# A change to a kernel

A Trainium2 kernel in raw Bass. Each change is traced through the code before it is run; then its result is given, and at the end why.

## The inputs

From the reference program:

~~~python
kernel_name = 'mk_gnn_ffn_d1_gnn_r16_0338d9'
~~~

The reference program's inputs, by name, type and shape:

~~~text
x: float32 [625, 768]
src: int32 [20000]
dst: int32 [20000]
L0_gnn_W1: float32 [768, 1024]
L0_gnn_a_src1: float32 [4, 256]
L0_gnn_a_dst1: float32 [4, 256]
L0_gnn_b1: float32 [1024]
L0_gnn_g1: float32 [1024]
L0_gnn_be1: float32 [1024]
L0_gnn_Wr1: float32 [768, 1024]
L0_gnn_br1: float32 [1024]
L0_gnn_W2: float32 [1024, 768]
L0_gnn_a_src2: float32 [1, 768]
L0_gnn_a_dst2: float32 [1, 768]
L0_gnn_b2: float32 [768]
L0_gnn_g2: float32 [768]
L0_gnn_be2: float32 [768]
L0_gnn_Wr2: float32 [1024, 768]
L0_gnn_br2: float32 [768]
L0_ffn_ln1_g: float32 [768]
L0_ffn_ln1_b: float32 [768]
L0_ffn_ln2_g: float32 [768]
L0_ffn_ln2_b: float32 [768]
L0_ffn_Wq: float32 [12, 768, 64]
L0_ffn_Wk: float32 [12, 768, 64]
L0_ffn_Wv: float32 [12, 768, 64]
L0_ffn_Wp: float32 [768, 768]
L0_ffn_bp: float32 [768]
L0_ffn_Wg: float32 [768, 8]
L0_ffn_W1: float32 [8, 768, 3072]
L0_ffn_b1: float32 [8, 3072]
L0_ffn_W2: float32 [8, 3072, 768]
L0_ffn_b2: float32 [8, 768]
~~~

## The kernel

This version passes the check below. Parts that the changes do not touch are left out, as marked.

~~~python
from contextlib import ExitStack
import concourse.bass as bass
from concourse import mybir
F32, F16, I32, U32 = mybir.dt.float32, mybir.dt.float16, mybir.dt.int32, mybir.dt.uint32
ACT = mybir.ActivationFunctionType
ALU = mybir.AluOpType
AX_X = mybir.AxisListType.X
BIG = 1e30
BANK = 512
SLOT = 2 * BANK
SLOTS = 4
def item_plan(T, HEADS, FH, FC):
    plan = [(("edges",), "D"), (("bounds",), "D")]
    plan += [(("x0T", t), "AD"[t % 2]) for t in range(T)]
    for t in range(T):
        plan += [(("xl1", t), "A"), (("count", t), "D")]
    for layer, heads in ((1, HEADS), (2, 1)):
        if layer == 2:
            for t in range(T + 1):
                if t < T:
                    plan.append((("h1T", t), "D"))
                if t >= 1:
# ... lines 23 to 60 left out
def gnn_moe_kernel(nc, x, src, dst, g_W1, g_as1, g_ad1, g_b1, g_g1, g_be1, g_Wr1, g_br1, g_W2, g_as2, g_ad2,
                   g_b2, g_g2, g_be2, g_Wr2, g_br2, ln1_g, ln1_b, ln2_g, ln2_b, Wq, Wk, Wv, Wp, bp, Wg,
                   W1, b1, W2, b2, out):
    N, D = x.shape
    NE = src.shape[0]
    P = 125
    T = N // P
    HEADS, HID = g_as1.shape
    HC = HEADS * HID
    FH, _, HS = Wq.shape
    E, _, DF = W1.shape
    KD, KH = D // 128, HC // 128
    FC = FH * HS // 128
    G, J = 40, NE // (40 * P)
    assert T * P == N and G * J * P == NE and FC * 128 == FH * HS and HS == 64
    SCALE = float(D) ** -0.5
    EPS = 1e-5
    PP, NP = P + 1, N + 1
    C, CW = 6, DF // 6
    CK = CW // 128
    assert CW == BANK and C % 2 == 0
    BR = 128
    NB = T + E - 1
# ... lines 84 to 89 left out
    hs_dram = nc.dram_tensor("sorted_tokens", [(NB + 2) * BR, D], F32, kind="Internal").ap()
    ts_dram = nc.dram_tensor("sorted_totals", [(NB + 2) * BR, D], F32, kind="Internal").ap()
    is_dram = nc.dram_tensor("sorted_ids", [(NB + 2) * BR, 1], I32, kind="Internal").ap()
    NOWHERE = 1 << 20
    with ExitStack() as ctx:
        def sem(name):
            return ctx.enter_context(nc.semaphore(name))
        SW = 6144
        area = ctx.enter_context(nc.sbuf_tensor("area", [128, 6 * SW], F32))
        TW, XW, CWD = KH * (N + 1), T * D, T * N
        low = ctx.enter_context(nc.sbuf_tensor("low", [128, TW + 2 * XW + CWD], F32))
        psum = ctx.enter_context(nc.psum_tensor("psum", [128, SLOTS * SLOT], F32))
        def A(slot, at, n, parts=128):
            return area[0:parts, slot * SW + at:slot * SW + at + n]
        def v3(ap, a):
            return ap.rearrange("p (a b) -> p a b", a=a)
        T_ = low[:, 0:TW]
        X_ = low[0:P, TW:TW + XW]
        S_ = low[0:P, TW + XW:TW + 2 * XW]
        C_ = low[0:P, TW + 2 * XW:TW + 2 * XW + CWD]
# ... lines 110 to 117 left out
        def parts(slot, n):
            return [A(slot, q * n // 2, n // 2).bitcast(F16) for q in range(2)]
        SCALE_UP = 64.0
# ... lines 121 to 123 left out
        AHEAD_G = 4
# ... lines 125 to 146 left out
        QW, KW = T * PP // 2, FC * NP // 2
# ... lines 148 to 150 left out
        QT = [[v3(q_places[2 * h + part].bitcast(F16), T) for part in range(2)] for h in range(FH)]
        KT = [v3(A(3, part * KW, KW).bitcast(F16), FC) for part in range(2)]
        Vt = [v3(A(2, part * T * D // 2, T * D // 2, P).bitcast(F16), T) for part in range(2)]
        O = v3(A(0, 0, T * D, P), T)
# ... lines 155 to 158 left out
        ROWS = 5
# ... lines 160 to 169 left out
        RING = 6
        raw = [low[:, at + q * W1W:at + (q + 1) * W1W] for at in (TW, TW + 2 * XW, TW + XW) for q in range(2)]
        assert W1W == W2W and 2 * W1W + D <= XW and 2 * W1W <= CWD
        y_o = low[:, TW + 2 * W1W:TW + 2 * W1W + D]
        xt = T_[:, 0:D]
        turned = v3(xt, KD)
        at_t = [D]
        def carve(n):
            at_t[0] += n
            assert at_t[0] <= 4400
            return T_[:, at_t[0] - n:at_t[0]]
# ... lines 181 to 184 left out
        UNITS = [(w, c, q) for s in range(1, C + 2) for w, c in ((1, s - 1), (2, s - 2)) if 0 <= c < C
                 for q in range(2)]
        U = len(UNITS)
        unit_of = {key: u for u, key in enumerate(UNITS)}
        assert U % RING == 0
        def unit_parts(u):
            w, c, q = UNITS[u]
            n = (KD if w == 1 else CK) // 2
            return [part[:, q * n:(q + 1) * n, :] for part in (w1_s if w == 1 else w2_s)[c]]
        def raw_view(u):
            return v3(raw[u % RING], (KD if UNITS[u][0] == 1 else CK) // 2)
        smalls = ctx.enter_context(nc.sbuf_tensor("smalls", [128, 528], F32))
        carved = [0]
        def small(parts, *shape, dt=F32):
            n = 1
            for k in shape:
                n *= k
            v = smalls[0:parts, carved[0]:carved[0] + n]
            carved[0] += n
            assert carved[0] <= 528
            if dt is not F32:
                v = v.bitcast(dt)
            return v3(v, shape[0]) if len(shape) == 2 else v
# ... lines 208 to 217 left out
        ids = small(128, 1, dt=U32)
        tab = small(1, 4, NB, dt=I32)
        nblocks = small(1, 1, dt=I32)
        at3 = 4096 + 2 * N + 4 * J * G
        g_i, mm_s, v_b = A(3, at3, 2, G), A(3, at3 + 2, 2, G), A(3, at3 + 4, 2 * T, G)
        first_node, touches = A(3, at3 + 14, T, G), A(3, at3 + 19, T, G)
        vm, rr, ri = A(3, at3 + 24, 1, 2 * T), A(3, at3 + 25, 2 * T, 1), A(3, at3 + 35, 2 * T, 1).bitcast(I32)
        nowhere = A(3, at3 + 45, NB + 2).bitcast(I32)
        assert at3 + 45 + NB + 2 <= SW
        at2 = [5120]
        def scratch(parts, *shape):
            n = shape[0] * (shape[1] if len(shape) == 2 else 1)
            v = A(2, at2[0], n, parts)
            at2[0] += n
            assert at2[0] <= SW
            return v3(v, shape[0]) if len(shape) == 2 else v
# ... lines 234 to 236 left out
        nblk, nblk_sum, start, active, active_sum, order, base8, junk8 = (scratch(P, E) for _ in range(8))
        block_no, match, prod, tab_f = scratch(1, NB), scratch(1, NB, E), scratch(1, NB, E), scratch(1, 4, NB)
        before = A(3, 2 * KW + N + D, PP // 2, P).bitcast(F16)[:, 0:P]
        ones16 = scratch(P, PP // 2).bitcast(F16)[:, 0:P]
# ... lines 241 to 250 left out
        act_emptied, dve_emptied = sem("act_emptied"), sem("dve_emptied")
# ... lines 252 to 264 left out
        summed = sem("summed")
# ... lines 266 to 277 left out
        turned_ok = sem("turned_ok")
        xt_in, xt_used, xtT, ht_ok = sem("xt_in"), sem("xt_used"), sem("xtT"), sem("ht_ok")
        hid_mm, hid_cp, hid_tr, hid_relu, hid_used = (sem(n) for n in ("hid_mm", "hid_cp", "hid_tr", "hid_relu", "hid_used"))
        hidhi_ok = sem("hidhi_ok")
        y_cp, y_out, rest_in = sem("y_cp"), sem("y_out"), sem("rest_in")
        tokens_drained, go = sem("tokens_drained"), sem("go")
        ids_scattered, totals_scattered = sem("ids_scattered"), sem("totals_scattered")
        sel_ok = sem("sel_ok")
        def place(name, n=SLOT, parts=128):
            s = item[name] % SLOTS
            return psum[0:parts, s * SLOT:s * SLOT + n]
        def free(pe, name):
            if item[name] >= SLOTS:
                who, n = emptied[item[name] - SLOTS]
                pe.wait_ge(act_emptied if who == "A" else dve_emptied, n)
        def done(eng, name):
            eng.wait_ge(made, item[name] + 1)
        def was_emptied(eng, name):
            who, n = emptied[item[name]]
            eng.wait_ge(act_emptied if who == "A" else dve_emptied, n)
        def tview(name, k, n, parts=128):
            return v3(place(name, k * 128, parts), k)[:, :, 0:n]
        def bcast(row, parts):
            return bass.AP(tensor=row.tensor, offset=row.offset, ap=[[0, parts], [1, row.shape[0]]])
        def spread(ap, shape, keep):
            steps = [[0, shape[1]], [0, shape[2]]]
            steps[keep - 1] = [1, shape[keep]]
            return bass.AP(tensor=ap.tensor, offset=ap.offset, ap=[[ap.ap[0][0], shape[0]], *steps])
        PARTS = ((0, 0), (0, 1), (1, 0))
        POOL_UNITS = [u for u in range(U) if u % 3 == 2]
        def wait_split(eng, a, u, back_=0):
            mine = POOL_UNITS if u in POOL_UNITS else [k for k in range(U) if k not in POOL_UNITS]
            eng.wait_ge(pool_low_ok if u in POOL_UNITS else dve_low_ok,
                        a * len(mine) + (1 + back_) * len(mine) + mine.index(u) + 1)
        def wait_chunk(eng, a, w, c):
            wait_split(eng, a, unit_of[w, c, 1])
            if (unit_of[w, c, 1] in POOL_UNITS) != (unit_of[w, c, 0] in POOL_UNITS):
                wait_split(eng, a, unit_of[w, c, 0])
        HALVES = (slice(0, 64), slice(64, 128))
        AHEAD, PER_STEP = 3, U // (C + 2)
        assert U % (C + 2) == 0
        def slice_(convert, a, b, k):
            for u in range(k * PER_STEP, (k + 1) * PER_STEP):
                convert(a, b, u)
        def expert_blocks(eng, convert, first_tokens, block_steps, block_end):
            blocks = eng.value_load(nblocks[0:1, 0:1], min_val=1, max_val=NB)
            first_tokens(0)
            for k in range(AHEAD):
                slice_(convert, 0, 0, k)
            with eng.Fori(0, blocks) as b:
                e = eng.value_load(tab[0:1, 0, bass.ds(b, 1)], min_val=0, max_val=E - 1)
                a = eng.value_load(tab[0:1, 1, bass.ds(b, 1)], min_val=0, max_val=E - 1)
                is_first = eng.value_load(tab[0:1, 2, bass.ds(b, 1)], min_val=0, max_val=1)
                new_next = eng.value_load(tab[0:1, 3, bass.ds(b, 1)], min_val=0, max_val=1)
                SPLIT = C + 2 - AHEAD
                with eng.If(is_first > 0):
                    for s_ in range(SPLIT):
                        block_steps(b, e, s_)
                        slice_(convert, a, b, s_ + AHEAD)
                with eng.Else():
                    for s_ in range(SPLIT):
                        block_steps(b, e, s_)
                with eng.If(new_next > 0):
                    for s_ in range(SPLIT, C + 2):
                        block_steps(b, e, s_)
                        slice_(convert, a + 1, b + 1, s_ - SPLIT)
                with eng.Else():
                    for s_ in range(SPLIT, C + 2):
                        block_steps(b, e, s_)
                block_end(b)
        block = ctx.enter_context(nc.Block())
        @block.sync
        def _(sp):
            sp.dma_start(edge_i[:, 0, :], src.rearrange("(g n) -> g n", g=G)).then_inc(edges_in, 16)
            sp.dma_start(edge_i[:, 1, :], dst.rearrange("(g n) -> g n", g=G)).then_inc(edges_in, 16)
            for t in range(T):
                sp.dma_start(tok[:, t, :], x[t * P:(t + 1) * P, :]).then_inc(x_in, 16)
            sp.dma_start(w1_g, g_W1.rearrange("(k p) n -> p k n", p=128)).then_inc(w1g_in, 16)
            sp.dma_start(wr1_g, g_Wr1.rearrange("(k p) n -> p k n", p=128)).then_inc(wr1g_in, 16)
            for r, a in zip(row_a, (g_as1, g_ad1)):
                sp.dma_start(r, bcast(a.rearrange("h c -> (h c)"), P)).then_inc(arows1_in, 16)
            for n, a in (("br1", g_br1), ("b1", g_b1), ("g1", g_g1), ("be1", g_be1)):
                sp.dma_start(row1[n], bcast(a, P)).then_inc(rows1_in, 16)
            for i, a in enumerate((ln1_g, ln1_b, ln2_g, ln2_b)):
                sp.dma_start(cols[:, i, :], a.rearrange("(k p) -> p k", p=128),
                             allow_slow_non_contiguous=True).then_inc(small_in, 16)
            sp.dma_start(wg_s[:, :, :], Wg.rearrange("(k p) e -> p k e", p=128)).then_inc(small_in, 16)
            done(sp, ("count", T - 1))
            sp.dma_start(v3(staged, KH), g_W2.rearrange("(k p) n -> p k n", p=128)).then_inc(w2g_in, 16)
            sp.wait_ge(g_low, 1)
            sp.dma_start(v3(staged, KH), g_Wr2.rearrange("(k p) n -> p k n", p=128)).then_inc(wr2g_in, 16)
            sp.wait_ge(epi_c, T)
            for n, a in (("br2", g_br2), ("b2", g_b2), ("g2", g_g2), ("be2", g_be2)):
                sp.dma_start(row2[n], bcast(a, P)).then_inc(rows2_in, 16)
            for r, a in zip(row_a2, (g_as2, g_ad2)):
                sp.dma_start(r, bcast(a.rearrange("h c -> (h c)"), P)).then_inc(arows2_in, 16)
            def load_heads(whole, W, signal):
                for k in range(KD):
                    sp.dma_start(v3(whole, KD)[:, k, :].rearrange("p (h s) -> p h s", h=FH),
                                 W[:, k * 128:(k + 1) * 128, :].rearrange("h p s -> p h s")).then_inc(signal, 16)
# ... lines 378 to 393 left out
            sp.wait_ge(routed, 1)
            blocks = sp.value_load(nblocks[0:1, 0:1], min_val=1, max_val=NB)
            sp.wait_ge(summed, T)
            with sp.Fori(0, blocks) as b:
                e = sp.value_load(tab[0:1, 0, bass.ds(b, 1)], min_val=0, max_val=E - 1)
                a = sp.value_load(tab[0:1, 1, bass.ds(b, 1)], min_val=0, max_val=E - 1)
                is_first = sp.value_load(tab[0:1, 2, bass.ds(b, 1)], min_val=0, max_val=1)
                with sp.If(is_first > 0):
                    for u, (w, c, q) in enumerate(UNITS):
# ... lines 403 to 408 left out
                        if w == 1:
                            half_chunk = W1[bass.ds(e, 1), q * D // 2:(q + 1) * D // 2, c * CW:(c + 1) * CW]
                        else:
                            half_chunk = W2[bass.ds(e, 1), c * CW + q * CW // 2:c * CW + (q + 1) * CW // 2, :]
                        sp.dma_start(raw_view(u), half_chunk.rearrange("a (k p) n -> p (a k) n", p=128))\
                            .then_inc(raw_in[u % RING], 16)
        @block.gpsimd
        def _(pool):
            n = [0]
            def link(ins):
                n[0] += 1
                ins.then_inc(pstep, 1)
                pool.wait_ge(pstep, n[0])
# ... lines 422 to 436 left out
            zeros = zero16.bitcast(F32)
            zsrc = bass.AP(tensor=zeros.tensor, offset=zeros.offset, ap=[[zeros.ap[0][0], 128], [0, NB + 2], [1, 256]])
            for rows in (hs_dram, ts_dram):
                for c in range(0, D, 256):
                    pool.dma_start(rows.rearrange("(q p) n -> p q n", p=BR)[:, :, c:c + 256],
                                   zsrc).then_inc(padded, 16)
            link(pool.iota(token_id, pattern=[[P, T]], base=0, channel_multiplier=1))
            link(pool.memset(ids, NOWHERE))
            link(pool.memset(nowhere, NOWHERE))
            pool.dma_start(is_dram.rearrange("(p q) n -> p (q n)", p=BR), nowhere).then_inc(padded, 16)
            norms = [0]
            def inverse_root(t0, t1):
                norms[0] += 1
                pool.wait_ge(var_ok, norms[0])
                link(pool.tensor_scalar(rstd[:, t0:t1], mv[:, t0:t1, 1], EPS, None, ALU.add))
                pool.tensor_tensor(rstd[:, t0:t1], rstd[:, t0:t1], half[:, t0:t1], ALU.pow).then_inc(rstd_ok, 1)
            inverse_root(0, T)
            def split(loaded, n, whole, high_low):
                pool.wait_ge(loaded, n)
                link(pool.tensor_scalar(whole, whole, SCALE_UP, None, ALU.mult))
                link(pool.tensor_copy(high_low[0], whole))
                pool.tensor_tensor(high_low[1], whole, high_low[0], ALU.subtract).then_inc(weights_split, 1)
# ... lines 459 to 488 left out
            link(pool.memset(zero8, 0.0))
            link(pool.iota(block_no, pattern=[[1, NB]], base=0, channel_multiplier=0, allow_small_or_imprecise_dtypes=True))
            link(pool.iota(iota8, pattern=[[1, E]], base=0, channel_multiplier=0, allow_small_or_imprecise_dtypes=True))
            pool.iota(desc8, pattern=[[-1, E]], base=E, channel_multiplier=0,
                      allow_small_or_imprecise_dtypes=True).then_inc(consts, 1)
            for q in range(2):
                rows = slice(q * KD * D // 2, (q + 1) * KD * D // 2)
                split(wp_in, 32, wp_staged[q], [part[:, rows] for part in wp_parts])
            done(pool, ("OT", 0))
            pool.memset(A(2, 0, T * 64 + D), 0.0).then_inc(zeroed, 1)
            for t in range(T):
                inverse_root(t, t + 1)
            pool.wait_ge(padded, 32 * (D // 256) + 16)
            pool.wait_ge(ln_done["n2"], T)
            pool.wait_ge(routed, 1)
            for t in range(T):
                pool.indirect_dma_start(hs_dram, bass.IndirectOffsetOnAxis(ap=pos_i[:, t:t + 1], axis=0),
                                        n2[:, t, :], None).then_inc(scattered, 16)
            for t in range(T):
                pool.indirect_dma_start(is_dram, bass.IndirectOffsetOnAxis(ap=pos_i[:, t:t + 1], axis=0),
                                        token_id[:, t:t + 1], None).then_inc(ids_scattered, 16)
            was_emptied(pool, ("b2sum", T - 1))
            for t in range(T):
                pool.indirect_dma_start(ts_dram, bass.IndirectOffsetOnAxis(ap=pos_i[:, t:t + 1], axis=0),
                                        total[:, t, :], None).then_inc(totals_scattered, 16)
            pool.wait_ge(scattered, 16 * T)
            pool.wait_ge(summed, T)
            link(pool.memset(y_o, 0.0))
            def low_unit(a, u):
                high_, low_ = unit_parts(u)
                pool.wait_ge(high_ok, a * U + (u + 1))
                pool.tensor_tensor(low_, raw_view(u), high_, ALU.subtract).then_inc(pool_low_ok, 1)
            def send_rows():
                pool.indirect_dma_start(out, bass.IndirectOffsetOnAxis(ap=ids, axis=0), y_o, None,
                                        bounds_check=N - 1, oob_is_err=False).then_inc(y_out, 16)
            pool.sem_inc(pool_low_ok, len(POOL_UNITS))
            blocks = pool.value_load(nblocks[0:1, 0:1], min_val=1, max_val=NB)
            with pool.Fori(0, blocks) as b:
                a = pool.value_load(tab[0:1, 1, bass.ds(b, 1)], min_val=0, max_val=E - 1)
                is_first = pool.value_load(tab[0:1, 2, bass.ds(b, 1)], min_val=0, max_val=1)
                early = AHEAD * PER_STEP
                with pool.If(is_first > 0):
                    for u in POOL_UNITS:
                        if u < early:
                            low_unit(a, u)
                pool.wait_ge(y_cp, b + 1)
                pool.sem_inc(go, 1)
                send_rows()
                with pool.If(is_first > 0):
                    for u in POOL_UNITS:
                        if u >= early:
                            low_unit(a, u)
            blocks = pool.value_load(nblocks[0:1, 0:1], min_val=1, max_val=NB)
            pool.wait_ge(y_cp, blocks + 1)
            pool.sem_inc(go, 1)
            send_rows()
            pool.wait_ge(y_out, blocks * 16 + 16)
            pool.sem_inc(go, 1)
        @block.scalar
        def _(act):
            last = [-1]
            def emptied_by(name, ins):
                assert plan[item[name]][1] == "A" and item[name] > last[0]
                last[0] = item[name]
                ins.then_inc(act_emptied, 1)
            def copy(name, dst, src):
                done(act, name)
                emptied_by(name, act.activation(dst, src, ACT.Copy))
# ... lines 557 to 560 left out
            def no_edge(d):
                act.wait_ge(counted, d + 1)
                act.activation(absent[:, d, :], counts[:, d, :], ACT.Relu, scale=-BIG, bias=big).then_inc(absent_ok, 1)
            for d in range(T):
                lo = act.value_load(ri[0:1, 2 * d + 1:2 * d + 2], min_val=0, max_val=G - 1)
                groups = act.value_load(ri[0:1, 2 * d:2 * d + 1], min_val=1, max_val=G)
                if d:
                    done(act, ("count", d - 1))
                act.sem_inc(distance_ok[d], 1)
                act.sem_inc(src_act_ready[d], 1)
                with act.Fori(0, groups) as i:
                    act.wait_ge(src_act_ready[d], i + 1)
                    act.activation(distance[:, 0:N], iota16[:, 0:N], ACT.Abs, scale=-1.0,
                                   bias=eT[:, 0, J - 1, bass.ds(lo + i, 1)]).then_inc(distance_ok[d], 1)
                    act.wait_ge(distance_ok[d], i + 2)
                    act.sem_inc(act_turn, 1)
                    act.wait_ge(oh_used[d], i + 1)
                    act.activation(oh_src[:, bass.ds(i % AHEAD_G * (J * NP) + (J - 1) * NP, N)], distance[:, 0:N],
                                   ACT.Relu, scale=-1.0, bias=ones[0:P, 0:1]).then_inc(src_act_ready[d], 1)
                copy(("xl1", d), xl1[:, d, :], place(("xl1", d), HC, P))
# ... lines 581 to 583 left out
            def xl2_copy(t):
                done(act, ("xl2", t))
                emptied_by(("xl2", t), act.activation(xl2[:, t, :], place(("xl2", t), D, P), ACT.Copy, scale=1.0 / SCALE_UP))
            def graph_high(loaded, high_low):
                act.wait_ge(loaded, 16)
                act.activation(high_low[0], staged, ACT.Copy, scale=SCALE_UP).then_inc(g_high, 1)
            for layer, heads in ((1, HEADS), (2, 1)):
# ... lines 591 to 602 left out
                for i in range(n + 2):
                    g = before_ + i
                    def probT_copy():
                        if i >= 4:
                            done(act, ("agg", layer, i - 4))
                        copy(("probT", layer, i - 2), probT[i % 2], tview(("probT", layer, i - 2), T, P, P))
                    def source_row(h):
                        copy(("src_row", layer, h), src_row[h % 2], place(("src_row", layer, h), N, P))
                    if i < n:
# ... lines 612 to 614 left out
                        if t == 0:
                            was_emptied(act, ("src_row", layer, h))
                        if i >= 4:
                            done(act, ("probT", layer, i - 4))
# ... lines 619 to 628 left out
            def V_high(t):
                done(act, ("V", t))
                act.activation(Vt[0][:, t, :], place(("V", t), D, P), ACT.Copy, scale=1.0 / SCALE_UP).then_inc(part_high, 1)
            def weights_high(loaded, whole, high_low):
                act.wait_ge(loaded, 16 * KD)
                act.activation(high_low[0], whole, ACT.Copy, scale=SCALE_UP).then_inc(w_high, 1)
# ... lines 635 to 637 left out
            for t in range(T):
# ... lines 639 to 647 left out
                emptied_by(("hT", t), ins)
                was_emptied(act, ("hT", t))
                act.activation(hT[0][:, :, t * P:(t + 1) * P], raw_, ACT.Copy).then_inc(hT_high, 1)
                if t >= 1:
# ... lines 652 to 666 left out
            for i in range(n + 3):
# ... lines 668 to 674 left out
                if i < n:
                    was_emptied(act, ("score", i))
                    if i >= 4:
                        was_emptied(act, ("pv", i - 4))
                    w = (i // FH + 1) * P
                    act.activation(abuf[i % ROWS][:, 0:w], abuf[i % ROWS][:, 0:w], ACT.Exp, scale=-1.0,
# ... lines 681 to 697 left out
            act.wait_ge(routed, 1)
            act.sem_inc(hid_cp, 2)
            def high_part(a, b, u):
                w, c, q = UNITS[u]
                if c == C - 1:
                    act.wait_ge(scattered, 16 * T)
                if c == 2:
                    done(act, ("b2sum", T - 1))
                act.wait_ge(raw_in[u % RING], a * (U // RING * 16) + (u // RING + 1) * 16)
                act.wait_ge(hid_mm if w == 1 else hid_used, b * C + (c + 1))
                act.activation(unit_parts(u)[0], raw_view(u), ACT.Copy).then_inc(high_ok, 1)
            def tokens_high(b):
                act.wait_ge(turned_ok, b + 1)
                act.wait_ge(hid_mm, b * C + C)
                act.activation(ht[0], turned, ACT.Copy).then_inc(hthi_ok, 1)
            def block_steps(b, e, s_):
                if s_ < C:
                    act.wait_ge(hid_mm, b * C + (C + s_ + 1))
                    act.wait_ge(hid_tr, b * C + (s_ + 1))
                    act.activation(hid[s_ % 2], psum[:, (s_ % 2) * BANK:(s_ % 2 + 1) * BANK],
                                   ACT.Copy).then_inc(hid_cp, 1)
                if s_ == 4:
                    act.wait_ge(ids_scattered, 16 * T)
                    act.wait_ge(totals_scattered, 16 * T)
                    act.wait_ge(y_out, b * 16 + 16)
                    act.dma_start(y_o, ts_dram[bass.ds(b * BR, BR), :]).then_inc(rest_in, 16)
                    act.dma_start(ids, is_dram.bitcast(U32)[bass.ds(b * BR, BR), :]).then_inc(rest_in, 16)
                if s_ == C:
                    tokens_high(b + 1)
                if 1 <= s_ <= C:
                    c = s_ - 1
                    act.wait_ge(relu_ok, b * C + (c + 1))
                    act.wait_ge(hid_used, b * C + (C + c - 1))
                    act.activation(hidT[c % 2][0], v3(relu, CK), ACT.Copy).then_inc(hidhi_ok, 1)
            def block_end(b):
                act.wait_ge(ht_ok, b + 2)
                act.dma_start(xt, hs_dram[bass.ds(b * BR + 2 * BR, BR), :]).then_inc(xt_in, 16)
            act.wait_ge(scattered, 16 * T)
            act.dma_start(xt, hs_dram[0:BR, :]).then_inc(xt_in, 16)
            def first_tokens(b):
                tokens_high(b)
                act.wait_ge(ht_ok, b + 1)
                act.dma_start(xt, hs_dram[BR:2 * BR, :]).then_inc(xt_in, 16)
            expert_blocks(act, high_part, first_tokens, block_steps, block_end)
            blocks = act.value_load(nblocks[0:1, 0:1], min_val=1, max_val=NB)
            act.wait_ge(xt_in, blocks * 16 + 32)
            act.sem_inc(tokens_drained, 1)
        @block.vector
        def _(dve):
            n = [0]
            def link(ins):
                n[0] += 1
                ins.then_inc(step, 1)
                dve.wait_ge(step, n[0])
            last = [-1]
            def emptied_by(name, ins):
                assert plan[item[name]][1] == "D" and item[name] > last[0]
                last[0] = item[name]
                ins.then_inc(dve_emptied, 1)
            norms = [0]
            def variance(view, width, t0=0, t1=T):
                for t in range(t0, t1):
                    for q in range(2):
                        ins = dve.bn_stats(stats[:, t, 6 * q:6 * q + 6], view[:, t, q * width // 2:(q + 1) * width // 2])
                link(ins)
                for t in range(t0, t1):
                    ins = dve.bn_aggr(mv[:, t, :], stats[:, t, :])
                ins.then_inc(var_ok, 1)
                norms[0] += 1
                dve.wait_ge(rstd_ok, norms[0])
            def normal(out_, in_, t):
                return dve.tensor_scalar(out_, in_, mv[:, t, 0:1], rstd[:, t:t + 1], ALU.subtract, ALU.mult)
# ... lines 770 to 778 left out
            for q in range(2):
                link(dve.tensor_scalar(v3(v_b, T)[:, :, q], touches, g_i[:, q:q + 1], None, ALU.mult))
            dve.sem_inc(bounds_v, 1)
            done(dve, ("edges",))
            dve.tensor_reduce(vm, place(("edges",))[0:2 * T, BANK:BANK + G], AX_X, ALU.max).then_inc(bounds_v, 1)
            emptied_by(("edges",), dve.tensor_copy(
                eT[:, :, :, 0:G], place(("edges",), 2 * J * G, P).rearrange("p (a j g) -> p a j g", a=2, j=J)))
            done(dve, ("bounds",))
            emptied_by(("bounds",), dve.tensor_copy(rr, place(("bounds",), 2 * T, 1)))
            was_emptied(dve, ("bounds",))
            rv = rr.rearrange("p (d a) -> p a d", a=2)
            link(dve.tensor_scalar(rv[:, 1, :], rv[:, 1, :], -1.0, float(G), ALU.mult, ALU.add))
# ... lines 791 to 803 left out
            def attention_values(layer, t, heads, width, xl, rows):
                was_emptied(dve, (f"xl{layer}", t))
                for h in range(heads):
                    for q, (row, a, sign) in enumerate(zip(rows, (a_src, a_dst), (1.0, -1.0))):
                        junk = TW + (2 * h + q) * width
                        ins = dve.tensor_tensor_reduce(low[0:P, junk:junk + width], xl[:, t, h * width:(h + 1) * width],
                                                       row[:, h * width:(h + 1) * width], sign, 0.0, ALU.mult,
                                                       ALU.add, a[:, t, h:h + 1])
                link(ins)
            for d in range(T):
                lo = dve.value_load(ri[0:1, 2 * d + 1:2 * d + 2], min_val=0, max_val=G - 1)
                groups = dve.value_load(ri[0:1, 2 * d:2 * d + 1], min_val=1, max_val=G)
                columns = iota16[:, P * d:P * d + P]
                columns = bass.AP(tensor=columns.tensor, offset=columns.offset, ap=[columns.ap[0], [0, J], [1, P]])
                with dve.Fori(0, groups) as i:
                    dve.wait_ge(oh_used[d], i + 1)
                    dve.sem_inc(dve_turn, 1)
                    dve.tensor_tensor(v3(oh_dst[:, bass.ds(i % AHEAD_G * (J * 128), J * 128)], J)[:, :, 0:P], columns,
                                      eT[:, 1, :, bass.ds(lo + i, 1)].broadcast_to([P, J, P]), ALU.is_equal)
                    for j in range(J - 1):
                        ins = dve.tensor_scalar(oh_src[:, bass.ds(i % AHEAD_G * (J * NP) + j * NP, N)], iota16[:, 0:N],
                                                eT[:, 0, j, bass.ds(lo + i, 1)], None, ALU.is_equal)
                    ins.then_inc(oh_ready[d], 1)
                attention_values(1, d, HEADS, HID, xl1, row_a)
                done(dve, ("count", d))
                emptied_by(("count", d), dve.tensor_copy(counts[:, d, :], place(("count", d), N, P)))
                was_emptied(dve, ("count", d))
                diag = counts[:, d, P * d:P * d + P]
                dve.tensor_tensor(diag, diag, ident[0:P, 0:P], ALU.add).then_inc(counted, 1)
            diag_src = low[0:P, TW + XW + CWD:TW + XW + CWD + N]
            def source_diagonals(layer, h):
                if (layer, h) != (1, 0):
                    done(dve, ("src_row", *((layer, h - 1) if h else (1, HEADS - 1))))
                for t in range(T):
                    ins = dve.tensor_scalar(diag_src[:, t * P:(t + 1) * P], ident[0:P, 0:P], a_src[:, t, h:h + 1],
                                            None, ALU.mult)
                ins.then_inc(row_ok, 1)
            def graph_attention(layer, heads, width, agg, bias_row):
                n_, before_ = heads * T, 0 if layer == 1 else HEADS * T
                source_diagonals(layer, 0)
                for i in range(n_ + 3):
# ... lines 845 to 863 left out
                    if i >= 3:
# ... lines 865 to 868 left out
                        emptied_by(("agg", layer, i - 3), dve.scalar_tensor_tensor(
                            out=agg[:, t, h * width:(h + 1) * width], in0=place(("agg", layer, i - 3), width, P),
                            scalar=rinv[:, q], in1=bias_row[:, h * width:(h + 1) * width], op0=ALU.mult, op1=ALU.add))
                was_emptied(dve, ("agg", layer, n_ - 1))
            dve.wait_ge(padded, 32 * (D // 256) + 16)
            dve.wait_ge(rows1_in, 64)
# ... lines 875 to 879 left out
            def graph_low(n, high_low):
                dve.wait_ge(g_high, n)
                dve.scalar_tensor_tensor(out=high_low[1], in0=staged, scalar=SCALE_UP, in1=high_low[0], op0=ALU.mult,
                                         op1=ALU.subtract).then_inc(g_low, 1)
# ... lines 884 to 906 left out
            def weights_low(n, whole, high_low):
                dve.wait_ge(w_high, n)
                dve.scalar_tensor_tensor(out=high_low[1], in0=whole, scalar=SCALE_UP, in1=high_low[0], op0=ALU.mult,
                                         op1=ALU.subtract).then_inc(w_low, 1)
            def hT_lows(t):
                dve.wait_ge(hT_high, t + 1)
                columns = slice(t * P, (t + 1) * P)
                dve.tensor_tensor(hT[1][:, :, columns], v3(hT_raw[t % 2], KD), hT[0][:, :, columns],
                                  ALU.subtract).then_inc(hT_low, 1)
# ... lines 916 to 933 left out
            def V_low(t):
                dve.wait_ge(part_high, t + 1)
                emptied_by(("V", t), dve.scalar_tensor_tensor(
                    out=Vt[1][:, t, :], in0=place(("V", t), D, P), scalar=1.0 / SCALE_UP, in1=Vt[0][:, t, :],
                    op0=ALU.mult, op1=ALU.subtract))
# ... lines 939 to 997 left out
            for t in range(T):
                done(dve, ("proj", t))
                emptied_by(("proj", t), dve.scalar_tensor_tensor(
                    out=tok[:, t, :], in0=place(("proj", t), D, P), scalar=1.0 / SCALE_UP, in1=tok[:, t, :],
                    op0=ALU.mult, op1=ALU.add))
                was_emptied(dve, ("proj", t))
                link(dve.tensor_tensor(tok[:, t, :], tok[:, t, :], bp_row, ALU.add))
                variance(tok, D, t, t + 1)
                normal(n2[:, t, :], tok[:, t, :], t).then_inc(ln_done["n2"], 1)
                dve.tensor_tensor(total[:, t, :], total[:, t, :], tok[:, t, :], ALU.add).then_inc(summed, 1)
            was_emptied(dve, ("gate", T - 1))
            def by_token(ap):
                return bass.AP(tensor=ap.tensor, offset=ap.offset, ap=[ap.ap[0], [1, T], [0, E]])
# ... lines 1011 to 1017 left out
            emptied_by(("rank",), dve.tensor_copy(cum, v3(place(("rank",), (T + 1) * E, P), T + 1)))
            was_emptied(dve, ("rank",))
            number = cum[:, T, :]
            link(dve.tensor_scalar(nblk, number, 0.0, None, ALU.is_gt))
            for q in range(1, T):
                link(dve.scalar_tensor_tensor(out=nblk, in0=number, scalar=float(q * BR), in1=nblk,
                                              op0=ALU.is_gt, op1=ALU.add))
            link(dve.tensor_scalar(active, nblk, 0.0, None, ALU.is_gt))
# ... lines 1026 to 1028 left out
            link(dve.tensor_tensor(order, active_sum, active, ALU.subtract))
            link(dve.tensor_scalar(base8, start, float(BR), None, ALU.mult))
            for t in range(T):
                link(dve.tensor_tensor(cum[:, t, :], cum[:, t, :], base8, ALU.add))
# ... lines 1033 to 1035 left out
            def over(ap, keep):
                return spread(ap, (1, NB, E), keep)
            link(dve.tensor_tensor(match, over(block_no, 1), over(start, 2), ALU.is_ge))
            link(dve.tensor_tensor(prod, over(block_no, 1), over(nblk_sum, 2), ALU.is_lt))
# ... lines 1040 to 1045 left out
            link(dve.tensor_reduce(tab_f[:, 2, :], prod, AX_X, ALU.add))
            link(dve.tensor_copy(tab_f[:, 3, NB - 1:NB], zero8[0:1, 0:1]))
            link(dve.tensor_copy(tab_f[:, 3, 0:NB - 1], tab_f[:, 2, 1:NB]))
            link(dve.tensor_copy(tab, tab_f))
            dve.tensor_copy(nblocks, nblk_sum[0:1, E - 1:E]).then_inc(routed, 1)
            done(dve, ("selT",))
            emptied_by(("selT",), dve.tensor_copy(v3(selT, T)[0:E, :, 0:P], tview(("selT",), T, P, E)))
            for t in range(T):
                done(dve, ("b2sum", t))
                dve.wait_ge(summed, T)
                emptied_by(("b2sum", t), dve.tensor_tensor(total[:, t, :], place(("b2sum", t), D, P), total[:, t, :], ALU.add))
            dve.sem_inc(hid_relu, 2)
            dve.sem_inc(dve_low_ok, U - len(POOL_UNITS))
            def low_part(a, b, u):
                if u not in POOL_UNITS:
                    high_, low_ = unit_parts(u)
                    dve.wait_ge(high_ok, a * U + (u + 1))
                    dve.tensor_tensor(low_, raw_view(u), high_, ALU.subtract).then_inc(dve_low_ok, 1)
            def turn_in(b):
                dve.wait_ge(xt_used, b + 1)
                for k in range(KD):
                    ins = dve.tensor_scalar(turned[:, k, :], psum[:, 6 * BANK + k * BR:6 * BANK + (k + 1) * BR],
                                            cols[:, 2, k:k + 1], cols[:, 3, k:k + 1], ALU.mult, ALU.add)
                ins.then_inc(turned_ok, 1)
            def tokens_low(b):
                dve.wait_ge(hthi_ok, b + 1)
                dve.tensor_tensor(ht[1], turned, ht[0], ALU.subtract).then_inc(ht_ok, 1)
            def first_tokens(b):
                turn_in(b)
                tokens_low(b)
            def block_steps(b, e, s_):
                if s_ == 3:
                    turn_in(b + 1)
                if 1 <= s_ <= C:
                    c = s_ - 1
                    dve.wait_ge(hid_tr, b * C + (c + 3))
                    dve.wait_ge(hidhi_ok, b * C + (c + 1))
                    dve.wait_ge(hid_relu, b * C + (c + 2))
                    for j in range(CK):
                        ins = dve.tensor_scalar(
                            relu[:, j * BR:(j + 1) * BR], psum[:, (2 + c % 2) * BANK + j * BR:(2 + c % 2) * BANK + (j + 1) * BR],
                            b1T[:, bass.ds(e * (C * CK) + (c * CK + j), 1)], 0.0, ALU.add, ALU.max)
                    ins.then_inc(relu_ok, 1)
                    if c == C - 1:
                        tokens_low(b + 1)
                    dve.wait_ge(hidhi_ok, b * C + (c + 2))
                    dve.tensor_tensor(hidT[c % 2][1], v3(relu, CK), hidT[c % 2][0],
                                      ALU.subtract).then_inc(hid_relu, 1)
            def block_end(b):
                dve.wait_ge(hid_used, b * C + 2 * C)
                dve.wait_ge(rest_in, b * 32 + 32)
                dve.tensor_tensor(v3(y_o, 2), v3(psum[:, 4 * BANK:6 * BANK], 2)[:, :, 0:D // 2], v3(y_o, 2),
                                  ALU.add).then_inc(y_cp, 1)
            dve.sem_inc(hidhi_ok, 1)
            dve.sem_inc(y_cp, 1)
            expert_blocks(dve, low_part, first_tokens, block_steps, block_end)
        @block.tensor
        def _(pe):
            def turn(name, k, tile):
                free(pe, name)
                w = tile.shape[-1] // k
                parts = tile.shape[0]
                for q in range(k):
                    ins = pe.transpose(place(name)[0:w, q * 128:q * 128 + parts], tile[:, q * w:(q + 1) * w],
                                       ident[0:parts, 0:parts])
                ins.then_inc(made, 1)
            def product(name, k, left, right, width, parts):
                free(pe, name)
                at = 0
                while at < width:
                    w = min(BANK, width - at)
                    for q in range(k):
                        ins = pe.matmul(place(name)[0:parts, at:at + w], left(q), right(q)[:, at:at + w],
                                        start=(q == 0), stop=(q == k - 1))
                    at += w
                ins.then_inc(made, 1)
            pe.wait_ge(bounds_v, 1)
            out_e = place(("edges",))
            for a in range(2):
                for j in range(J):
                    pe.transpose(out_e[0:P, (a * J + j) * G:(a * J + j + 1) * G], edge_f[:, a, P * j:P * j + P],
                                 ident[0:G, 0:G])
            pe.transpose(out_e[0:2 * T, BANK:BANK + G], v_b, ident[0:G, 0:G]).then_inc(made, 1)
            pe.wait_ge(bounds_v, 2)
            pe.transpose(place(("bounds",))[0:1, 0:2 * T], vm, ident[0:2 * T, 0:2 * T]).then_inc(made, 1)
# ... lines 1131 to 1133 left out
            pe.wait_ge(w1g_in, 16)
            was_emptied(pe, ("x0T", T - 1))
            was_emptied(pe, ("x0T", T - 2))
            pe.wait_ge(bounds_r, 1)
            for d in range(T):
                pe.sem_inc(oh_used[d], AHEAD_G)
                product(("xl1", d), KD, lambda k: aT6[:, k, d * P:(d + 1) * P], lambda k: w1_g[:, k, :], HC, P)
                groups = pe.value_load(ri[0:1, 2 * d:2 * d + 1], min_val=1, max_val=G)
                free(pe, ("count", d))
                low_, high = place(("count", d))[0:P, 0:BANK], place(("count", d))[0:P, BANK:N]
                pe.matmul(low_, zero16[:, 0:P], zero16[:, 0:BANK], start=True, stop=False)
                pe.matmul(high, zero16[:, 0:P], zero16[:, 0:N - BANK], start=True, stop=False)
                with pe.Fori(0, groups) as i:
                    pe.wait_ge(oh_ready[d], i + 1)
                    pe.wait_ge(src_act_ready[d], i + 2)
                    for j in range(J):
                        targets = oh_dst[:, bass.ds(i % AHEAD_G * (J * 128) + j * 128, P)]
                        at = i % AHEAD_G * (J * NP) + j * NP
                        pe.matmul(low_, targets, oh_src[:, bass.ds(at, BANK)], start=False, stop=False)
                        ins = pe.matmul(high, targets, oh_src[:, bass.ds(at + BANK, N - BANK)], start=False, stop=False)
                    ins.then_inc(oh_used[d], 1)
                pe.matmul(low_, zero16[:, 0:P], zero16[:, 0:BANK], start=False, stop=True)
                pe.matmul(high, zero16[:, 0:P], zero16[:, 0:N - BANK], start=False, stop=True).then_inc(made, 1)
            def graph_attention(layer, heads, width, xl):
                n_, before_ = heads * T, 0 if layer == 1 else HEADS * T
                for i in range(n_ + 2):
                    if i == 0 or (i % T == T - 2 and i // T + 1 < heads):
                        name = ("src_row", layer, (i + 2) // T)
                        free(pe, name)
                        pe.wait_ge(row_ok, (i + 2) // T + 1 + (HEADS if layer == 2 else 0))
                        for c0, c1 in [(t * P, (t + 1) * P) for t in range(T - 1)] + [(N - P, BANK), (BANK, N)]:
                            ins = pe.matmul(place(name)[0:P, c0:c1], ones[0:P, 0:P],
                                            low[0:P, TW + XW + CWD + c0:TW + XW + CWD + c1], start=True, stop=True)
# ... lines 1167 to 1170 left out
                    if i >= 2:
                        h = (i - 2) // T
                        was_emptied(pe, ("probT", layer, i - 2))
                        product(("agg", layer, i - 2), T, lambda k: probT[i % 2][:, k, :],
                                lambda k: xl[:, k, h * width:(h + 1) * width], width, P)
# ... lines 1176 to 1180 left out
            def by_h1(name, t, high_low):
                product((name, t), 3 * KH, lambda k: h1T[PARTS[k % 3][0]][:, k // 3, t * P:(t + 1) * P],
                        lambda k: v3(high_low[PARTS[k % 3][1]], KH)[:, k // 3, :], D, P)
            for t in range(T + 1):
# ... lines 1185 to 1187 left out
                if t >= 1:
                    was_emptied(pe, ("h1T", t - 1))
                    by_h1("xl2", t - 1, w2_parts)
            graph_attention(2, 1, D, xl2)
# ... lines 1192 to 1203 left out
            def turned_product(name, c, high_low):
                product((name, c), 3 * KD,
                        lambda k: v3(high_low[PARTS[k % 3][0]], KD)[:, k // 3, c * 128:(c + 1) * 128],
                        lambda k: hT[PARTS[k % 3][1]][:, k // 3, 0:N], N, 128)
# ... lines 1208 to 1211 left out
            for c in range(FC):
                turned_product("KT", c, wk_parts)
            was_emptied(pe, ("QT", FC - 1))
            was_emptied(pe, ("KT", FC - 1))
            n_ = T * FH
            for i in range(n_ + 3):
# ... lines 1218 to 1225 left out
                if i >= 3:
                    t, h = divmod(i - 3, FH)
                    if i == 3:
                        was_emptied(pe, ("V", T - 1))
                    was_emptied(pe, ("attT", i - 3))
                    product(("pv", i - 3), 3 * (t + 1), lambda k: attT[(i - 3) % 2][PARTS[k % 3][0]][:, k // 3, 0:P],
                            lambda k: Vt[PARTS[k % 3][1]][:, k // 3, h * HS:(h + 1) * HS], HS, P)
# ... lines 1233 to 1272 left out
            def turn_tokens(b):
                pe.wait_ge(xt_in, b * 16 + 16)
                for k in range(KD):
                    ins = pe.transpose(psum[:, 6 * BANK + k * BR:6 * BANK + (k + 1) * BR],
                                       xt[:, k * 128:(k + 1) * 128], ident)
                ins.then_inc(xt_used, 1)
            turn_tokens(0)
            with pe.Fori(0, blocks) as b:
                a = pe.value_load(tab[0:1, 1, bass.ds(b, 1)], min_val=0, max_val=E - 1)
                def first_product(c):
                    if c == 0:
                        pe.wait_ge(ht_ok, b + 1)
                    wait_chunk(pe, a, 1, c)
                    pe.wait_ge(hid_cp, b * C + (c + 1))
                    for k in range(KD):
                        for x_, w_ in PARTS:
                            ins = pe.matmul(psum[:, (c % 2) * BANK:(c % 2 + 1) * BANK], ht[x_][:, k, :],
                                            w1_s[c][w_][:, k, :], start=(k == 0 and x_ + w_ == 0),
                                            stop=(k == KD - 1 and x_ == 1))
                    ins.then_inc(hid_mm, 1)
                def turn_hidden(c):
                    pe.wait_ge(hid_cp, b * C + (c + 3))
                    pe.wait_ge(hid_relu, b * C + (c + 1))
                    for j in range(CK):
                        ins = pe.transpose(psum[:, (2 + c % 2) * BANK + j * BR:(2 + c % 2) * BANK + (j + 1) * BR],
                                           hid[c % 2][:, j * 128:(j + 1) * 128], ident)
                    ins.then_inc(hid_tr, 1)
                def second_product(c):
                    wait_chunk(pe, a, 2, c)
                    pe.wait_ge(hid_relu, b * C + (c + 3))
                    if c == 0:
                        pe.wait_ge(y_cp, b + 1)
                    for j in range(CK):
                        for x_, w_ in PARTS:
                            for q in range(2):
                                ins = pe.matmul(psum[:, (4 + q) * BANK:(4 + q) * BANK + D // 2],
# ... lines 1309 to 1311 left out
                                                stop=(c == C - 1 and j == CK - 1 and x_ == 1))
                    ins.then_inc(hid_used, 1)
                for s_ in range(C + 2):
                    if s_ < C:
# ... lines 1316 to 1322 left out
_INS = ['x', 'src', 'dst', 'L0_gnn_W1', 'L0_gnn_a_src1', 'L0_gnn_a_dst1', 'L0_gnn_b1', 'L0_gnn_g1', 'L0_gnn_be1',
# ... lines 1324 to 1327 left out
_OUTS = [((625, 768), 'float32')]
def kernel(**inputs):
# ... lines 1330 to 1335 left out
    for name in _INS:
        a = _np.ascontiguousarray(inputs[name])
        arrays[f"in_{name}_dram"] = a
        args.append(nc.dram_tensor(f"in_{name}_dram", a.shape, _mybir.dt.from_np(a.dtype), kind="ExternalInput").ap())
    for i, (shape, dtype) in enumerate(_OUTS):
        dt = _mybir.dt.from_np(_np.dtype(dtype))
        args.append(nc.dram_tensor(f"out_{i}_dram", shape, dt, kind="ExternalOutput").ap())
# ... lines 1343 to 1347 left out
~~~

## The check

Each version is built for the chip and then run in the instruction-level simulator with its race detector on. The run must end, and the outputs must be finite and agree with the reference within bounds. A version can fail by a data race, a semaphore race, a deadlock, NaN or inf, wrong values, a read of memory that it has not written, or a refusal by the build. The simulator fills memory that was never written with NaN and refuses most reads of bytes that still belong to an earlier tile.

## Change 1, to the kernel above

~~~diff
--- before.py
+++ after.py
@@ -319,7 +319,7 @@
         def slice_(convert, a, b, k):
             for u in range(k * PER_STEP, (k + 1) * PER_STEP):
                 convert(a, b, u)
-        def expert_blocks(eng, convert, first_tokens, block_steps, block_end):
+        def expert_blocks(eng, convert, first_tokens, block_steps):
             blocks = eng.value_load(nblocks[0:1, 0:1], min_val=1, max_val=NB)
             first_tokens(0)
             for k in range(AHEAD):
@@ -344,7 +344,6 @@
                 with eng.Else():
                     for s_ in range(SPLIT, C + 2):
                         block_steps(b, e, s_)
-                block_end(b)
         block = ctx.enter_context(nc.Block())
         @block.sync
         def _(sp):
@@ -513,7 +512,7 @@
                                         total[:, t, :], None).then_inc(totals_scattered, 16)
             pool.wait_ge(scattered, 16 * T)
             pool.wait_ge(summed, T)
-            link(pool.memset(y_o, 0.0))
+            pool.memset(y_o, 0.0).then_inc(rest_in, 32)
             def low_unit(a, u):
                 high_, low_ = unit_parts(u)
                 pool.wait_ge(high_ok, a * U + (u + 1))
@@ -722,23 +721,23 @@
                     act.wait_ge(y_out, b * 16 + 16)
                     act.dma_start(y_o, ts_dram[bass.ds(b * BR, BR), :]).then_inc(rest_in, 16)
                     act.dma_start(ids, is_dram.bitcast(U32)[bass.ds(b * BR, BR), :]).then_inc(rest_in, 16)
-                if s_ == C:
-                    tokens_high(b + 1)
                 if 1 <= s_ <= C:
                     c = s_ - 1
                     act.wait_ge(relu_ok, b * C + (c + 1))
                     act.wait_ge(hid_used, b * C + (C + c - 1))
                     act.activation(hidT[c % 2][0], v3(relu, CK), ACT.Copy).then_inc(hidhi_ok, 1)
-            def block_end(b):
-                act.wait_ge(ht_ok, b + 2)
-                act.dma_start(xt, hs_dram[bass.ds(b * BR + 2 * BR, BR), :]).then_inc(xt_in, 16)
+                if s_ == C:
+                    tokens_high(b + 1)
+                if s_ == C + 1:
+                    act.wait_ge(ht_ok, b + 2)
+                    act.dma_start(xt, hs_dram[bass.ds(b * BR + 2 * BR, BR), :]).then_inc(xt_in, 16)
             act.wait_ge(scattered, 16 * T)
             act.dma_start(xt, hs_dram[0:BR, :]).then_inc(xt_in, 16)
             def first_tokens(b):
                 tokens_high(b)
                 act.wait_ge(ht_ok, b + 1)
                 act.dma_start(xt, hs_dram[BR:2 * BR, :]).then_inc(xt_in, 16)
-            expert_blocks(act, high_part, first_tokens, block_steps, block_end)
+            expert_blocks(act, high_part, first_tokens, block_steps)
             blocks = act.value_load(nblocks[0:1, 0:1], min_val=1, max_val=NB)
             act.wait_ge(xt_in, blocks * 16 + 32)
             act.sem_inc(tokens_drained, 1)
@@ -1076,6 +1075,8 @@
             def block_steps(b, e, s_):
                 if s_ == 3:
                     turn_in(b + 1)
+                if s_ == 1:
+                    add_rest(b)
                 if 1 <= s_ <= C:
                     c = s_ - 1
                     dve.wait_ge(hid_tr, b * C + (c + 3))
@@ -1086,19 +1087,22 @@
                             relu[:, j * BR:(j + 1) * BR], psum[:, (2 + c % 2) * BANK + j * BR:(2 + c % 2) * BANK + (j + 1) * BR],
                             b1T[:, bass.ds(e * (C * CK) + (c * CK + j), 1)], 0.0, ALU.add, ALU.max)
                     ins.then_inc(relu_ok, 1)
-                    if c == C - 1:
-                        tokens_low(b + 1)
                     dve.wait_ge(hidhi_ok, b * C + (c + 2))
                     dve.tensor_tensor(hidT[c % 2][1], v3(relu, CK), hidT[c % 2][0],
                                       ALU.subtract).then_inc(hid_relu, 1)
-            def block_end(b):
-                dve.wait_ge(hid_used, b * C + 2 * C)
+                    if c == C - 1:
+                        tokens_low(b + 1)
+            def add_rest(b):
+                dve.wait_ge(hid_used, b * C + C)
                 dve.wait_ge(rest_in, b * 32 + 32)
                 dve.tensor_tensor(v3(y_o, 2), v3(psum[:, 4 * BANK:6 * BANK], 2)[:, :, 0:D // 2], v3(y_o, 2),
                                   ALU.add).then_inc(y_cp, 1)
             dve.sem_inc(hidhi_ok, 1)
-            dve.sem_inc(y_cp, 1)
-            expert_blocks(dve, low_part, first_tokens, block_steps, block_end)
+            was_emptied(dve, ("b2sum", T - 1))
+            dve.memset(psum[:, 4 * BANK:6 * BANK], 0.0)
+            expert_blocks(dve, low_part, first_tokens, block_steps)
+            blocks = dve.value_load(nblocks[0:1, 0:1], min_val=1, max_val=NB)
+            add_rest(blocks)
         @block.tensor
         def _(pe):
             def turn(name, k, tile):
~~~

### Trace

1. The hunks, in order.
   - `expert_blocks` loses the parameter `block_end` and its call at the end of each trip.
   - Pool: `link(pool.memset(y_o, 0.0))` becomes a memset with `.then_inc(rest_in, 32)`.
   - Act: `tokens_high(b + 1)` moves behind the `hidhi_ok` copy of s_ = C. The `xt` load moves from `block_end` to s_ = C + 1.
   - DVE: `add_rest(b)` is called at s_ = 1. `tokens_low(b + 1)` moves behind the `hid_relu` subtract. `block_end` becomes `add_rest`, with `hid_used` at `b * C + C`.
   - DVE start: `sem_inc(y_cp, 1)` goes. A wait and a memset of PSUM banks 4 and 5 come.
   - DVE end: `nblocks` is loaded and `add_rest(blocks)` is called.

2. Values: T = 5, C = 6, U = 24, PER_STEP = 3, SPLIT = 5. Each block's output is now added one block later.
   `hid_used`: the increment at the start is in lines left out. The old `block_end(0)` waited for 2C = 12 as the end of block 0's six second products, so the seed is 6. `add_rest(b)` waits for 6b + 6:
   - b = 0: 6, the seed.
   - b = 1: 12, all of block 0.
   - After the loop: 6·blocks + 6, the last block.

   Each wait names the block just before.

3. `rest_in`: Pool gives 32, and each block's two loads at act's s_ = 4 give 32.
   - `add_rest(0)` waits for 32.
   - `add_rest(1)` waits for 64.
   - `add_rest(blocks)` waits for 32·blocks + 32, the exact total.

   Could block 0's loads meet the first wait in place of the memset? They follow `act.wait_ge(y_out, b * 16 + 16)`. That needs Pool's send, which needs `y_cp` ≥ 1, which `add_rest(0)` raises after its own wait. The first 32 is therefore only the memset's. At 64 both loads must have arrived in full, so neither can stand in for the other.

4. Is the seeding itself allowed? The Trainium skill's DMA engines page advises a dedicated semaphore that is 0 at first DMA use. Here it stands at 32 and a compute instruction raises it by 32. The waits remain multiples of 16 and the ordering of step 3 prevents mixing. The skill does not say that the build refuses this, nor that an increment of 32 on a memset is refused. This remains as a residual risk.

5. `y_cp`: the seed is gone, and `add_rest(b)` raises it to b + 1.
   - PE's `second_product(0)` waits for b + 1, after the addition has read banks 4 and 5, so the previous block's sums are not overwritten.
   - Pool waits for b + 1 and sends block b − 1's rows.
   - Its final wait is blocks + 1, given by `add_rest(blocks)`.

   The number of sends is still blocks + 1. The first goes to `ids` = NOWHERE, beyond `bounds_check=N - 1`.

6. `y_o` and `ids` in a middle trip, b = 2. At DVE's s_ = 1 the addition adds block 1's PSUM to the totals loaded at act's s_ = 4 of block 1. Pool then sends with block 1's `ids`, giving `y_out` = 48. Act's s_ = 4 waits for 2·16 + 16 = 48 before it loads block 2's totals and ids. The rows, ids and totals agree. The removed `link` loses Pool's own wait for the memset, but Pool first reads `y_o` after `y_cp` ≥ 1, which stands behind `rest_in` ≥ 32.

7. The new PSUM memset. Could another engine still hold banks 4 and 5? They are slot 2. The five `b2sum` products go through DVE, and `was_emptied(dve, ("b2sum", T - 1))` waits for the last read. The plan's tail and some PE lines are left out. On the printed lines, the expert phase uses banks 0 and 1 for the first product, 2 and 3 for the hidden transpose and 6 and 7 for tokens. Only `second_product` writes 4 and 5, and it waits for `y_cp` ≥ 1. Five consecutive `b2sum` items would cover all four slots. Memset is fp32, which the PSUM page allows VectorE to write. The start flag of `second_product` is left out and unchanged. DVE writes do not change the bits, by the same page.

8. The memset has no increment, and `add_rest(0)` reads the same banks on the same engine. The Trainium skill's vector engine page warns that DRAIN does not make a same-engine read after a write safe. What stands between? `turn_in(0)` raises `turned_ok` on a later DVE instruction. Act's `tokens_high(0)` waits for it and raises `hthi_ok`, and `tokens_low(0)` does `dve.wait_ge(hthi_ok, b + 1)`. This all precedes s_ = 1. The PSUM page states that VectorE's queue is strict FIFO, so the later instruction's completion stands behind the memset's. The path through act is a semaphore wait and several DVE instructions intervene. It closes with `dve.wait_ge(hthi_ok, b + 1)`.

9. Deadlock around the new place. DVE in block b reaches s_ = 1 after s_ = 0 and slice k = 3 (units 9 to 11). It needs act's high parts for 9 and 10.
   - Unit 9 is W2 chunk 1, needing `hid_used` 6b + 2, from the previous block.
   - Its raw slot 3 was last used by unit 3, which DVE split earlier.
   - Unit 11's slot 5 was used by unit 5. Pool does units 2, 5 and 8 before its `y_cp` wait.

   Pool's units from 11 on now wait for DVE's s_ = 1. Does DVE need one of them before that? Unit 11's low part is read only by PE's W1 chunk 3. For the previous block's six second products, Pool's late units were released by `add_rest(b - 1)` at that block's s_ = 1. No cycle appears. In a block that is not first, the slices are skipped and the chain is shorter.

10. Act and DVE at s_ = 6, c = 5. Act waits for `relu_ok`, raises `hidhi_ok`, then runs `tokens_high(b + 1)`. DVE raises `relu_ok`, waits for `hidhi_ok`, subtracts, then waits for `hthi_ok` b + 2. Both have the same order, so neither waits backwards. `tokens_high(b + 1)` waits for `hid_mm` 6b + 12, every first product of block b, before `ht[0]` is overwritten; `ht[1]` follows through `hthi_ok`. `relu` is read by the subtract before the next write on the same engine, and the next write waits for `hidhi_ok` and `hid_relu`.

11. The `xt` load at s_ = 7 waits for `ht_ok` b + 2, raised by `tokens_low(b + 1)` at DVE's s_ = 6. Act now waits before slice k = 2 rather than after it. DVE's s_ = 6 needs its slice k = 0, whose high parts act issued at s_ = 5. Slice k = 1 comes after `tokens_low`. So `ht_ok` arrives without slice k = 2. `turned` aliases `xt`, and its last reader is that subtract. Both arms of the If reach s_ = 7, so each block issues one load and `xt_in` still ends at 16·blocks + 32.

12. The end: DVE loads `nblocks` as act and Pool already do, from words no printed line changes after `routed`. No caller of `block_end` remains.

13. No fault is found. The riskiest access is the read of banks 4 and 5 in `add_rest`, closed against PE by `pe.wait_ge(y_cp, b + 1)` and against the memset by the `hthi_ok` wait. What could still fail is the mixed seeding of `rest_in`, or the left-out PE lines. The forecast is a pass.

Verdict before the run: it passes the check (chance of passing: 83 in 100).

### Result

The version passed the check. It also gave the right result on a Trainium2 chip.

## Why change 1 passed

A near version failed with a data race:

~~~text
RaceCondition: Single-core race (core 0)
WRITE(psum) without proper synchronization with prior op READ(psum) which is DVE instruction #1054, but this WRITE is only synchronized with DVE instructions through #1053.
Prior Instruction I-4183 : DVE TensorTensor wait:S[summed]>=5 out=[dt.float32@low_set+9616:[[15813, 125], [1, 768]]] in=[dt.float32@psum_set+2048:[[4096, 125], [1, 768]], dt.float32@low_set+9616:[[15813, 125], [1, 768]]] op=AluOpType.add  update:S[dve_emptied]++1
Current Instruction I-4196 : DVE Memset out=[dt.float32@psum_set+2048:[[4096, 128], [1, 1024]]] mode=Const constant=0 
~~~

From that version to this one:

~~~diff
--- before.py
+++ after.py
@@ -1099,4 +1099,5 @@
                                   ALU.add).then_inc(y_cp, 1)
             dve.sem_inc(hidhi_ok, 1)
+            was_emptied(dve, ("b2sum", T - 1))
             dve.memset(psum[:, 4 * BANK:6 * BANK], 0.0)
             expert_blocks(dve, low_part, first_tokens, block_steps)
~~~

The place most easily broken is the new `dve.memset(psum[:, 4 * BANK:6 * BANK], 0.0)`. Banks 4 and 5 are slot 2, which a `b2sum` product used shortly before. The near version lacks `was_emptied(dve, ("b2sum", T - 1))`. Its message names both sides: I-4183, the DVE add that reads 768 columns from `psum_set+2048` (4 × 512, bank 4) and raises `dve_emptied`, and I-4196, the DVE memset of 1024 columns there. The memset was synchronized only through #1053, while the read is #1054.

The rule, from the message: program order on DVE does not count as order; a wait on the reader's increment does. The added line is that wait, on `dve_emptied`, for the last of the five `b2sum` reads, so it covers the blamed one too. `total` is not printed, but 9616 = 5008 + 3840 + 768 is the second row of `S_`, so the read is likely t = 1.

The vector engine page backs a wait for a same-engine read after a write. For this write after a read it is less direct: a tail of a tile is stale to a later reader, and nothing is said of a later writer.

The rest holds by count: `add_rest(b)` waits for `hid_used` 6b + 6 and `rest_in` 32b + 32, and PE waits for `y_cp` b + 1.

The trace in hindsight. The forecast was right. Step 7 decided it: it quoted the wait that the near version lacks, though its question was about "another engine", while the near failure is between two DVE instructions. Step 8 raised same-engine order, but for the later read in `add_rest`. Step 7 rested on left-out lines for the plan's tail and the start flag of `second_product`; step 2 inferred the `hid_used` seed of 6 from the old `block_end`. The pass settles step 4's doubt that the build or the semaphore check might refuse the increment of 32 on `rest_in`. The separate run on the chip gave the right result as well.

To carry over. When a change adds a write to a PSUM region that an earlier phase read on the same engine, check for a wait on that read's increment or on that of a later read of the engine, or for an explicit drain; the race detector does not take program order on the engine for it.
